# A change to a kernel

A Trainium2 kernel in raw Bass. Each change is traced through the code before it is run; then its result is given, and at the end why.

## The inputs

The reference program's inputs, by name, type and shape:

~~~text
L0_attn_x: float32 [2, 1024, 128]
L0_attn_ln_w: float32 [128]
L0_attn_ln_b: float32 [128]
L0_attn_qkv_w: float32 [384, 128]
L0_attn_qkv_b: float32 [384]
L0_attn_out_w: float32 [128, 128]
L0_attn_out_b: float32 [128]
L0_ffn_gate_w: float32 [128, 64]
L0_ffn_gate_b: float32 [64]
L0_ffn_w1: float32 [64, 128, 512]
L0_ffn_b1: float32 [64, 512]
L0_ffn_w2: float32 [64, 512, 128]
L0_ffn_b2: float32 [64, 128]
L1_attn_W_rvk: float32 [384, 128]
L1_attn_W_out: float32 [128, 128]
L1_attn_time_decay: float32 [128]
L1_attn_time_first: float32 [128]
L1_ffn_Wg: float32 [128, 8]
L1_ffn_W1: float32 [8, 128, 256]
L1_ffn_b1: float32 [8, 256]
L1_ffn_W2: float32 [8, 256, 128]
L1_ffn_b2: float32 [8, 128]
~~~

## The kernel

This version passes the check below. Parts that the changes do not touch are left out, as marked.

~~~python
from contextlib import ExitStack
import concourse.bass as bass
from concourse import mybir
ALU = mybir.AluOpType
ACT = mybir.ActivationFunctionType
AX = mybir.AxisListType.X
F32 = mybir.dt.float32
F16 = mybir.dt.float16
BF16 = mybir.dt.bfloat16
U32 = mybir.dt.uint32
P = 128
D = 128
LN_EPS = 1e-5
NORM_EPS = 1e-12
NEG_BIG = -1e38
def build(nc, x_d, ln_w_d, ln_b_d, qkv_w_d, qkv_b_d, out_w_d, out_b_d, gate_w_d, gate_b_d, w1_d, b1_d, w2_d, b2_d,
          rvk_w_d, rout_w_d, decay_d, first_d, wg_d, mw1_d, mb1_d, mw2_d, mb2_d, out_d):
    B, N, _ = x_d.shape
    T = B * N
    NT = T // P
    CH = 4
    NC = NT // CH
    BLK = CH * P
    HEADS, HD = 16, 8
    HG = 4
    NHG = HEADS // HG
    NG = NC * NHG
    KT_TILES = N // P
    VW = 16
    E0, TOPK, CAP, H0 = w1_d.shape[0], 3, 64, w1_d.shape[2]
    SLOTS = E0 * CAP
    NPAIR = E0 // 2
    E1, H1 = mw1_d.shape[0], mw1_d.shape[2]
    HC0 = H0 // P
    HC1 = H1 // P
    SCALE = float(HD) ** 0.5
    RING = 4
    ROUNDS = NPAIR // RING
    MOE_FROM = NG - 1 - ROUNDS
    PBUF = 4
    x_v = x_d.rearrange("b n d -> (b n) d").rearrange("(t p) d -> p t d", p=P)
    out_v = out_d.rearrange("b n d -> (b n) d").rearrange("(t p) d -> p t d", p=P)
    slot_in = nc.dram_tensor("slot_in", [SLOTS, D], F32, kind="Internal").ap()
    slot_out = nc.dram_tensor("slot_out", [SLOTS, D], F32, kind="Internal").ap()
    with ExitStack() as ctx:
        def sb(name, shape, dt=F32):
            return ctx.enter_context(nc.sbuf_tensor(name, shape, dt))
        def sem(name):
            return ctx.enter_context(nc.semaphore(name))
        RA = sb("region_a", [P, 11776])
        RB = sb("region_b", [P, 20480])
        def carve(region, at, words, dt=F32):
            v = region[:, at:at + words]
            return v if dt == F32 else v.bitcast(dt)
        X = carve(RA, 0, 2048).rearrange("p (t d) -> p t d", d=D)
        QKA = carve(RA, 2048, 4096).rearrange("p (s t d) -> p s t d", s=2, d=D)
        KS = carve(RA, 6144, 1024, F16).rearrange("p (n w d) -> p n w d", w=4, d=HD)
        QS = carve(RA, 7168, 1024, F16).rearrange("p (n w d) -> p n w d", w=4, d=HD)
        LG = carve(RA, 8192, 1024).rearrange("p (t e) -> p t e", e=E0)
        TMP = carve(RA, 9216, 1024)
        EQ = carve(RA, 10240, 1536, BF16).rearrange("p (k t e) -> p k t e", k=TOPK, e=E0)
        RW = 2816
# ... lines 63 to 69 left out
        KT = carve(RB, 0, 4096, F16).rearrange("p (g n) -> p g n", g=NHG)
        QT = carve(RB, 4096, 4096, F16).rearrange("p (g n) -> p g n", g=NHG)
        VA = carve(RB, 8192, 4096).rearrange("p (t h w) -> p t h w", h=HEADS, w=VW)
        PR = carve(RB, 12288, 8192).rearrange("p (a j n) -> p a j n", a=PBUF, j=HG)
        HN = carve(RB, 12288, 2048).rearrange("p (t d) -> p t d", d=D)
        XNT = carve(RB, 14336, 1024).rearrange("p (a n) -> p a n", a=2)
        HT = carve(RB, 15360, 1024).rearrange("p (a n) -> p a n", a=2)
        YG = carve(RB, 0, 6144).rearrange("p (t k d) -> p t k d", k=TOPK, d=D)
        HS = carve(RB, 14336, 2048).rearrange("p (a c n) -> p a c n", a=2, c=HC1)
        wkv = [carve(RB, 6144 + 512 * i, 512) for i in range(16)]
        KX, VX, ER, D1, D2, PM, F1, F2, EV, NU, DE, T1, RWa, RWb, OTT, _ = wkv
        RWT = [RWa, RWb]
        BASE = sb("base", [P, NT, D])
        XN = sb("xn", [P, NT, D])
        ident = sb("ident", [P, P])
        ident16 = sb("ident16", [P, P], F16)
        before = sb("before", [P, P], BF16)
        ones = sb("ones", [P, P], BF16)
        iota_e = sb("iota_e", [P, E0])
        WL = TMP.rearrange("p (j n) -> p j n", n=P)
        WT = sb("w_cols", [P, 8, P])
        SMALL = sb("small_rows", [20, P])
        COL = sb("small_cols", [P, 20])
# ... lines 93 to 96 left out
        WG = sb("wg", [P, E1])
        MB2 = sb("mb2", [E1, D])
        ST = sb("bn", [P, NT, 6])
        MV = sb("mean_var", [P, NT, 2])
        SD = sb("std", [P, NT])
        RS = sb("rstd", [P, NT])
        NQ = sb("norm2", [P, 128])
        NS = sb("norm", [P, 128])
        MX = sb("top", [P, NT, 8])
        IX = sb("top_i", [P, NT, 8], U32)
        IXF = sb("top_if", [P, NT, TOPK])
        GE = sb("gates", [P, NT, TOPK])
        GS = sb("gate_sum", [P, NT])
        POS = sb("pos", [P, TOPK, NT])
        VAL = sb("valid", [P, TOPK, NT])
        SLF = sb("slot_f", [P, TOPK, NT])
        SLG = sb("slot_gather", [P, TOPK, NT], U32)
        SLS = sb("slot_scatter", [P, TOPK, NT], U32)
        MH = sb("mask_bf", [P, NT, E0], BF16)
        MPRE = sb("mask_prefix", [P, NT, E0], BF16)
        OH = sb("heads_out", [P, NC, CH, NHG, 32])
        OTs = sb("av_out", [P, 2, BLK])
        STG = sb("staged_kqv", [P, 4096])
        KST = carve(STG, 0, 1024, F16).rearrange("p (a n) -> p a n", a=2)
        QST = carve(STG, 1024, 2048, F16).rearrange("p (a j n) -> p a j n", a=2, j=HG)
        VST = carve(STG, 3072, 1024).rearrange("p (a s j w) -> p a s j w", a=2, s=KT_TILES, j=HG)
        HB = sb("h_rows", [P, RING, H0])
        BT = sb("slot_in_t", [P, RING * P])
        HTS = XN[:].rearrange("p (i t) d -> p i (t d)", i=RING)
        Y = sb("y", [P, RING, D])
        XN2 = carve(STG, 0, 512).rearrange("p (t d) -> p t d", d=D)
        XN2T = carve(STG, 512, 1024).rearrange("p (a n) -> p a n", a=2)
        GTT = carve(STG, 1536, 1024).rearrange("p (a n) -> p a n", a=2)
        G8 = sb("g8", [P, 2, CH, E1])
        L8 = sb("l8", [P, CH, E1])
        P8 = sb("p8", [P, CH, E1])
# ... lines 133 to 136 left out
        WDEC = sb("w_decay", [P, 1])
        PP, AA, BB = (HB[:].rearrange("p i n -> p (i n)")[:, (BLK + 1) * i:(BLK + 1) * (i + 1)] for i in range(3))
        NEGW = sb("neg_w", [P, 1])
        ps = [ctx.enter_context(nc.psum_tensor(f"bank{i}", [P, 512], F32)) if i > 3 else None for i in range(8)]
        S = ctx.enter_context(nc.psum_tensor("scores", [P, HG, 512], F32))
        for i in range(4):
            ps[i] = S[:, i]
        AV = ps[4]
        LNW, LNB, DECAY, FIRST = (COL[:, 16 + i:17 + i] for i in range(4))
# ... lines 146 to 159 left out
        def chain(eng, name):
            count = [0]
            def link(ins):
                count[0] += 1
                ins.then_inc(s[name], 1)
                eng.wait_ge(s[name], count[0])
            return link
        block = ctx.enter_context(nc.Block())
        @block.sync
        def _(sp):
# ... lines 170 to 181 left out
            def load_up(m, i):
                sp.dma_start(ring_w1[i], w1_d[bass.ds(2 * m, 2)].rearrange("e p h -> p e h")).then_inc(ring_in_a[i], 16)
                for e in range(2):
                    rows = slice(CAP * e, CAP * e + CAP)
                    sp.dma_start(ring_b1[i][rows, :], b1_d[bass.ds(2 * m + e, 1)].rearrange("a n -> (a n)").partition_broadcast(CAP)
                                 ).then_inc(ring_in_a[i], 16)
            def load_down(m, i):
                sp.dma_start(ring_w2[i].rearrange("p e c d -> p e (c d)"),
                             w2_d[bass.ds(2 * m, 2)].rearrange("e (p c) d -> p e (c d)", c=HC0)).then_inc(ring_in_b[i], 16)
                for e in range(2):
                    rows = slice(CAP * e, CAP * e + CAP)
                    sp.dma_start(ring_b2[rows, i, :], b2_d[bass.ds(2 * m + e, 1)].rearrange("a n -> (a n)").partition_broadcast(CAP)
                                 ).then_inc(ring_in_b[i], 16)
            def load_slots(m, i):
                sp.dma_start(ring_in[i], slot_in[bass.ds(P * m, P)]).then_inc(ring_in_x[i], 16)
            def store_y(G):
                sp.wait_ge(s["y_sb"], G + 1)
                sp.dma_start(slot_out[bass.ds(P * RING * G, P * RING)].rearrange("(i p) d -> p i d", p=P), Y[:]).then_inc(s["y_out"], 16)
            def next_in(G):
                sp.wait_ge(s["bt_ps"], G + 1)
                for i in range(RING):
                    load_slots(RING * G + (RING + i), i)
                for i in range(RING):
                    sp.wait_ge(s["h_sb"], RING * G + (i + 1))
                    load_up(RING * G + (RING + i), i)
            sp.wait_ge(s["slots_ready"], 1)
            sp.wait_ge(s["base_done"], 2)
            for i in range(RING):
                load_up(i, i)
                load_down(i, i)
            sp.wait_ge(s["scattered"], 16 * TOPK * NT)
            for i in range(RING):
                load_slots(i, i)
# ... lines 215 to 223 left out
            store_y(ROUNDS - 1)
            sp.dma_start(MW1, mw1_d.rearrange("e p h -> p e h")).then_inc(s["mw_in"], 16)
            sp.dma_start(MW2, mw2_d.rearrange("e (c p) d -> p e c d", p=P)).then_inc(s["mw_in"], 16)
            for c in range(NC):
                sp.wait_ge(s["acc_done"], E1 * (c + 1))
                sp.dma_start(out_v[:, CH * c:CH * c + CH, :], BASE[:, CH * c:CH * c + CH, :]).then_inc(out_done[c % 2], 16)
            for a in range(2):
                sp.wait_ge(out_done[a], 16 * NC // 2)
        @block.gpsimd
        def _(pool):
            link = chain(pool, "pool_chain")
            g = nc.gpsimd
            link(g.memset(ident[:], 0.0))
            g.affine_select(out=ident[:], in_=ident[:], compare_op=ALU.not_equal, fill=1.0, base=0,
                            pattern=[[-1, P]], channel_multiplier=1).then_inc(s["const_ready"], 1)
            g.memset(HB[:], 0.0).then_inc(s["zero_ready"], 1)
            link(g.memset(ident16[:], 0.0))
            g.affine_select(out=ident16[:], in_=ident16[:], compare_op=ALU.not_equal, fill=1.0, base=0,
                            pattern=[[-1, P]], channel_multiplier=1)
            g.memset(ones[:], 1.0)
            link(g.memset(before[:], 1.0))
            g.affine_select(out=before[:], in_=before[:], compare_op=ALU.is_gt, fill=0.0, base=0,
                            pattern=[[1, P]], channel_multiplier=-1)
            g.iota(iota_e[:], [[1, E0]], base=0, channel_multiplier=0, allow_small_or_imprecise_dtypes=True)
            link(g.memset(VA, 0.0))
            g.memset(VA[:, :, :, HD:HD + 1], 1.0)
            g.memset(QST, 0.0).then_inc(s["const_ready"], 1)
            pool.wait_ge(s["xn_ready"], 1)
            pool.wait_ge(s["c_in"], 64)
            g.tensor_tensor(BASE[:], X, XN[:], ALU.add).then_inc(s["base_done"], 1)
            pool.wait_ge(s["base_done"], 1)
            g.tensor_tensor(BASE[:], BASE[:], out_b[:].unsqueeze(1).to_broadcast([P, NT, D]), ALU.add).then_inc(s["base_done"], 1)
            for c in range(NC):
                pool.wait_ge(s["hi_ready"], c + 1)
                qa = QKA[:, 0, CH * c:CH * c + CH, :].rearrange("p t (h d) -> p (t h) d", d=HD)
                g.tensor_tensor(QS[:, :, 2:4, :], qa.unsqueeze(2).to_broadcast([P, CH * HEADS, 2, HD]), QS[:, :, 0:2, :],
                                ALU.subtract).then_inc(s["lo_q"], 1)
            pool.wait_ge(s["zeroed"], 32)
            pool.wait_ge(s["slots_ready"], 1)
            for k in range(TOPK):
                for t in range(NT):
                    g.indirect_dma_start(slot_in, bass.IndirectOffsetOnAxis(SLS[:, k, t:t + 1], 0), XN[:, t, :], None,
                                         bounds_check=SLOTS - 1, oob_is_err=False).then_inc(s["scattered"], 16)
            pool.wait_ge(s["y_out"], 16 * ROUNDS)
            pool.wait_ge(s["staged"], NG)
            for c in range(NC):
                for t in range(CH * c, CH * c + CH):
                    for k in range(TOPK):
                        g.indirect_dma_start(YG[:, t, k, :], None, slot_out, bass.IndirectOffsetOnAxis(SLG[:, k, t:t + 1], 0),
                                             bounds_check=SLOTS - 1, oob_is_err=True).then_inc(gathered[c], 16)
            for c in range(NC):
                pool.wait_ge(s["d_ready"], 4 * c + 1)
                if c:
                    pool.wait_ge(s["rw_ready"], c)
                g.tensor_tensor(D2, KX, PP[:, 1:BLK + 1], ALU.subtract).then_inc(s["pool_wkv"], 1)
                pool.wait_ge(s["d_ready"], 4 * c + 3)
                g.tensor_tensor(F1, PP[:, 0:BLK], PM, ALU.subtract).then_inc(s["pool_wkv"], 1)
                pool.wait_ge(s["d_exp"], 4 * c + 2)
                g.tensor_tensor(EV, D2, VX, ALU.mult).then_inc(s["pool_wkv"], 1)
                pool.wait_ge(s["d_exp"], 4 * c + 4)
                g.tensor_tensor(T1, F2, VX, ALU.mult).then_inc(s["pool_wkv"], 1)
        @block.scalar
        def _(act):
# ... lines 287 to 310 left out
            for c in range(NC):
# ... lines 312 to 327 left out
                a.activation(KT[:, :, BLK * c:BLK * c + BLK], S[:, 0:2].rearrange("p b n -> p (b n)").bitcast(F16)
                             .rearrange("p (g n) -> p g n", g=NHG), ACT.Copy).then_inc(s["kt_sb"], 1)
            a.activation(WDEC[:], DECAY, ACT.Exp).then_inc(s["decay_exp"], 1)
            def exps(n, st, first=False):
                for h in range(2):
                    act.wait_ge(s["qk_ready"], 2 * n + (h + 1))
                    if not first and h == 0:
                        act.wait_ge(s["av_done"], n - (PBUF - 1))
                    a.activation(PR[:, st % PBUF, 2 * h:2 * h + 2, :], S[:, 2 * h:2 * h + 2, :], ACT.Exp, scale=SCALE
                                 ).then_inc(s["exp_done"], 1)
            def gelus(G):
                for i in range(RING):
                    act.wait_ge(s["h_sb"], RING * G + (i + 1))
                    a.activation(HB[:, i], HB[:, i], ACT.Gelu).then_inc(s["gelu_done"], 1)
            for st in range(KT_TILES):
                exps(st, st, first=st < PBUF)
                if st == 6:
                    act.wait_ge(s["top_ready"], 1)
                    a.activation(GE[:], GE[:], ACT.Exp).then_inc(s["gexp_ready"], 1)
            with act.Fori(1, MOE_FROM) as g:
                for st in range(KT_TILES):
# ... lines 349 to 354 left out
            for st in range(KT_TILES):
                exps(KT_TILES * (NG - 1) + st, st)
            def sqrt2(c):
                act.wait_ge(s["var2_ready"], c + 1)
                a.activation(SD[:, 0:CH], MV[:, 0:CH, 1], ACT.Sqrt).then_inc(s["std2_ready"], 1)
            def before_norm(c):
                act.wait_ge(s["ot_ps"], c + 1)
                if c:
                    act.wait_ge(s["x1_ps"], c)
                a.activation(OTT, ps[6][:], ACT.Copy).then_inc(s["ot_sb"], 1)
            def after_norm(c):
                act.wait_ge(s["xn2t_ps"], c + 1)
                if c >= 2:
                    act.wait_ge(s["up2"], E1 * HC1 * (c - 1))
                a.activation(XN2T[:, c % 2], ps[6][:], ACT.Copy).then_inc(s["xn2t_sb"], 1)
            def rvk(c):
                if c:
                    act.wait_ge(s["rw_ready"], c)
                act.wait_ge(s["rvk_ps"], 3 * c + 1)
                a.activation(KX, ps[6][:], ACT.Copy).then_inc(s["rvk_sb"], 1)
                act.wait_ge(s["rvk_ps"], 3 * c + 2)
                a.activation(VX, ps[7][:], ACT.Copy).then_inc(s["rvk_sb"], 1)
                act.wait_ge(s["l8_ready"], c + 1)
                a.activation(P8[:], L8[:], ACT.Exp).then_inc(s["p8_exp"], 1)
                act.wait_ge(s["rvk_ps"], 3 * c + 3)
                a.activation(ER, ps[6][:], ACT.Exp, scale=-1.0).then_inc(s["rvk_sb"], 1)
            def gates_cols(c):
                act.wait_ge(s["gt_ps"], c + 1)
                a.activation(GTT[0:E1, c % 2], ps[7][0:E1], ACT.Copy).then_inc(s["gt_sb"], 1)
            def wkv_exps(c):
                act.wait_ge(s["d_ready"], 4 * c + 2)
                a.activation(D1, D1, ACT.Exp).then_inc(s["d_exp"], 1)
                act.wait_ge(s["pool_wkv"], 4 * c + 1)
                a.activation(D2, D2, ACT.Exp).then_inc(s["d_exp"], 1)
                act.wait_ge(s["pool_wkv"], 4 * c + 2)
                a.activation(F1, F1, ACT.Exp).then_inc(s["d_exp"], 1)
                act.wait_ge(s["d_ready"], 4 * c + 4)
                a.activation(F2, F2, ACT.Exp).then_inc(s["d_exp"], 1)
            def relus(c, e):
                for k in range(HC1):
                    n = HC1 * (E1 * c + e) + k
                    act.wait_ge(s["up2"], n + 1)
                    if E1 * c + e >= 2 and k == 0:
                        act.wait_ge(s["down2"], E1 * c + e - 1)
                    a.activation(HS[:, e % 2, k], ps[2 * (e % 2) + k][:], ACT.Relu, bias=COL[:, HC1 * e + k:HC1 * e + k + 1]
                                 ).then_inc(s["relu_done"], 1)
            before_norm(0)
            sqrt2(0)
            after_norm(0)
            rvk(0)
            gates_cols(0)
            for c in range(NC):
                for e in range(E1):
                    relus(c, e)
                    if e == 0:
                        wkv_exps(c)
                    if c + 1 < NC:
                        if e == 2:
                            before_norm(c + 1)
                            sqrt2(c + 1)
                        if e == 4:
                            after_norm(c + 1)
                        if e == 6:
                            rvk(c + 1)
                        if e == 7:
                            gates_cols(c + 1)
        @block.vector
        def _(dve):
            link = chain(dve, "dve_chain")
            v = nc.vector
            def normalise(src, dst, i, waits=False):
                for t in range(NT):
                    if waits and t % CH == 0:
                        dve.wait_ge(x_in[t // CH], 16)
                    last = v.bn_stats(ST[:, t, :], src[:, t, :])
# ... lines 430 to 440 left out
                if dst is not HN:
                    last.then_inc(s["xn_ready"], 1)
                    dve.wait_ge(s["xn_ready"], 1)
            normalise(X, XN, 0, waits=True)
            normalise(XN, HN, 1)
            dve.wait_ge(s["c_in"], 64)
# ... lines 447 to 492 left out
            def evacuate(g):
                dve.wait_ge(s["av_done"], KT_TILES * (g + 1))
                if g >= 2:
                    dve.wait_ge(s["ep_ps"], g - 1)
                v.tensor_copy(OTs[:, g % 2], AV[:]).then_inc(s["a_evac"], 1)
            def divide(g):
                dve.wait_ge(s["ep_ps"], g + 1)
                o = ps[7][:].rearrange("p (t j w) -> p t j w", t=CH, w=32)
                sums = NQ[:, 0:CH * HG].rearrange("p (t j) -> p t j", t=CH)
                link(v.reciprocal(sums, o[:, :, :, HD]))
                for t in range(CH):
                    last = v.tensor_tensor(OH[:, g // NHG, t, g % NHG, :].rearrange("p (j d) -> p j d", d=HD), o[:, t, :, 0:HD],
                                           sums[:, t, :].unsqueeze(2).to_broadcast([P, HG, HD]), ALU.mult)
                last.then_inc(s["ep_used"], 1)
# ... lines 507 to 552 left out
            def moe_in(G):
                dve.wait_ge(s["bt_ps"], G + 1)
                if G:
                    dve.wait_ge(s["up_done"], RING * G)
                v.tensor_copy(BT[:], ps[6][:]).then_inc(s["bt_sb"], 1)
            def moe_h(G, i):
                dve.wait_ge(s["up_done"], RING * G + i + 1)
                if G:
                    dve.wait_ge(s["htr_ps"], RING * (G - 1) + i + 1)
                dve.wait_ge(ring_in_a[i], 48 * (G + 1))
                v.tensor_tensor(HB[:, i], ps[5 + i % 2][:], ring_b1[i], ALU.add).then_inc(s["h_sb"], 1)
            def moe_cols(G):
                for i in range(RING):
                    dve.wait_ge(s["htr_ps"], RING * G + i + 1)
                    if i == 0 and G:
                        dve.wait_ge(s["down_done"], G)
                    v.tensor_copy(HTS[:, i], ps[5 + i % 2][:]).then_inc(s["htr_sb"], 1)
            def moe_y(G):
                dve.wait_ge(s["down_done"], G + 1)
                if G:
                    dve.wait_ge(s["y_out"], 16 * G)
                for i in range(RING):
                    dve.wait_ge(ring_in_b[i], 48 * (G + 1))
                v.tensor_tensor(Y[:], ps[7][:].rearrange("p (i d) -> p i d", d=D), ring_b2, ALU.add).then_inc(s["y_sb"], 1)
            for g in range(1, NG):
                G = g - MOE_FROM
# ... lines 579 to 594 left out
            divide(NG - 1)
            def combine(c):
                dve.wait_ge(gathered[c], 16 * TOPK * CH)
                for k in range(TOPK):
                    for t in range(CH * c, CH * c + CH):
                        last = v.scalar_tensor_tensor(BASE[:, t, :], YG[:, t, k, :], GE[:, t, k:k + 1], BASE[:, t, :], ALU.mult, ALU.add)
                    link(last)
            def x1_norm(c):
                chunk = slice(CH * c, CH * c + CH)
                dve.wait_ge(s["x1_ps"], c + 1)
                xs = BASE[:, chunk, :]
                v.tensor_tensor(xs, xs, ps[7][:].rearrange("p (t d) -> p t d", d=D), ALU.add).then_inc(s["x1_sb"], 1)
                dve.wait_ge(s["x1_sb"], c + 1)
                for t in range(CH):
                    last = v.bn_stats(ST[:, t, :], BASE[:, CH * c + t, :])
                link(last)
                for t in range(CH):
                    last = v.bn_aggr(MV[:, t, :], ST[:, t, :])
                link(last)
                v.tensor_scalar(MV[:, 0:CH, 1], MV[:, 0:CH, 1], LN_EPS, None, ALU.add).then_inc(s["var2_ready"], 1)
                dve.wait_ge(s["std2_ready"], c + 1)
                link(v.reciprocal(RS[:, 0:CH], SD[:, 0:CH]))
                if c:
                    dve.wait_ge(s["xn2t_ps"], c)
                for t in range(CH):
                    last = v.tensor_scalar(XN2[:, t, :], BASE[:, CH * c + t, :], MV[:, t, 0:1], RS[:, t:t + 1], ALU.subtract, ALU.mult)
                last.then_inc(s["xn2_ready"], 1)
            def gates(c):
                dve.wait_ge(s["lg2_ps"], c + 1)
                lg = ps[7][:, 0:CH * E1].rearrange("p (t e) -> p t e", e=E1)
                link(v.tensor_reduce(S4[:], lg, AX, ALU.max))
                v.tensor_tensor(L8[:], lg, S4[:].unsqueeze(2).to_broadcast([P, CH, E1]), ALU.subtract).then_inc(s["l8_ready"], 1)
                dve.wait_ge(s["p8_exp"], c + 1)
                link(v.tensor_reduce(S4[:], P8[:], AX, ALU.add))
                link(v.reciprocal(S4[:], S4[:]))
                link(v.tensor_tensor(P8[:], P8[:], S4[:].unsqueeze(2).to_broadcast([P, CH, E1]), ALU.mult))
                for t in range(CH):
                    last = v.max(M8[:, t, :], P8[:, t, :])
                link(last)
                for t in range(CH):
                    last = v.max_index(I8[:, t, :], M8[:, t, :], P8[:, t, :])
                link(last)
                link(v.tensor_copy(I8F[:], I8[:, :, 0:2]))
                g8 = G8[:, c % 2]
                iota = iota_e[:, 0:E1].unsqueeze(1).to_broadcast([P, CH, E1])
                v.tensor_tensor(g8, iota, I8F[:, :, 0:1].to_broadcast([P, CH, E1]), ALU.is_equal)
                link(v.tensor_tensor(L8[:], iota, I8F[:, :, 1:2].to_broadcast([P, CH, E1]), ALU.is_equal))
                link(v.tensor_tensor(g8, g8, L8[:], ALU.add))
                v.tensor_tensor(g8, g8, P8[:], ALU.mult).then_inc(s["g_ready"], 1)
            def time_mix(c):
                scan = v.tensor_tensor_scan
                dve.wait_ge(s["rvk_sb"], 3 * c + 3)
                for st, first in ((PP, NEG_BIG), (AA, 0.0), (BB, 0.0)):
                    if (c * BLK) % N == 0:
                        last = v.memset(st[:, 0:1], first)
                    else:
                        last = v.tensor_copy(st[:, 0:1], st[:, BLK:BLK + 1])
                link(last)
                now, new = slice(0, BLK), slice(1, BLK + 1)
                scan(PP[:, new], NEGW[:].to_broadcast([P, BLK]), KX, PP[:, 0:1], ALU.add, ALU.max).then_inc(s["d_ready"], 1)
                dve.wait_ge(s["d_ready"], 4 * c + 1)
                v.scalar_tensor_tensor(D1, PP[:, now], NEGW[:], PP[:, new], ALU.add, ALU.subtract).then_inc(s["d_ready"], 1)
                v.scalar_tensor_tensor(PM, KX, FIRST, PP[:, now], ALU.add, ALU.max).then_inc(s["d_ready"], 1)
                dve.wait_ge(s["d_ready"], 4 * c + 3)
                v.scalar_tensor_tensor(F2, KX, FIRST, PM, ALU.add, ALU.subtract).then_inc(s["d_ready"], 1)
            def time_mix_out(c):
                scan = v.tensor_tensor_scan
                now, new = slice(0, BLK), slice(1, BLK + 1)
                dve.wait_ge(s["d_exp"], 4 * c + 2)
                scan(BB[:, new], D1, D2, BB[:, 0:1], ALU.mult, ALU.add)
                dve.wait_ge(s["pool_wkv"], 4 * c + 3)
                link(scan(AA[:, new], D1, EV, AA[:, 0:1], ALU.mult, ALU.add))
                dve.wait_ge(s["d_exp"], 4 * c + 4)
                v.tensor_tensor(NU, F1, AA[:, now], ALU.mult)
                link(v.tensor_tensor(DE, F1, BB[:, now], ALU.mult))
                link(v.tensor_tensor(DE, DE, F2, ALU.add))
                dve.wait_ge(s["pool_wkv"], 4 * c + 4)
                v.tensor_tensor(NU, NU, T1, ALU.add)
                link(v.scalar_tensor_tensor(DE, ER, 1.0, DE, ALU.add, ALU.mult))
                link(v.reciprocal(DE, DE))
                if c >= 2:
                    dve.wait_ge(s["fin_ps"], c - 1)
                v.tensor_tensor(RWT[c % 2], NU, DE, ALU.mult).then_inc(s["rw_ready"], 1)
            def accumulate(c, e):
                dve.wait_ge(s["down2"], E1 * c + e + 1)
                for t in range(CH):
                    y = BASE[:, CH * c + t, :]
                    last = v.scalar_tensor_tensor(y, ps[4 + e % 2][:, D * t:D * t + D], G8[:, c % 2, t, e:e + 1], y, ALU.mult, ALU.add)
                last.then_inc(s["acc_done"], 1)
                dve.wait_ge(s["acc_done"], E1 * c + e + 1)
            def mixed(c):
                dve.wait_ge(s["fin_ps"], c + 1)
                xs = BASE[:, CH * c:CH * c + CH, :]
                v.tensor_tensor(xs, xs, ps[6][:].rearrange("p (t d) -> p t d", d=D), ALU.add).then_inc(s["fin_sb"], 1)
                dve.wait_ge(s["fin_sb"], c + 1)
            dve.wait_ge(s["decay_exp"], 1)
            link(v.tensor_scalar(NEGW[:], WDEC[:], -1.0, None, ALU.mult))
            combine(0)
            x1_norm(0)
            gates(0)
            for c in range(NC):
                time_mix(c)
                for e in range(E1):
                    accumulate(c, e)
                    if e == 0:
                        time_mix_out(c)
                    if e == 2:
                        mixed(c)
                    if c + 1 < NC:
                        if e == 1:
                            combine(c + 1)
                        if e == 2:
                            x1_norm(c + 1)
                        if e == 5:
                            gates(c + 1)
        @block.tensor
        def _(pe):
            mm, tr = nc.tensor.matmul, nc.tensor.transpose
# ... lines 713 to 719 left out
            def turn(c):
                for src, bank, done, freed in ((XN, c % 2, "xnt_ps", "xnt_sb"), (HN, 2 + c % 2, "hnt_ps", "ht_sb")):
                    if src is HN:
                        pe.wait_ge(s["hn_ready"], c + 1)
                    if c >= 2:
                        pe.wait_ge(s[freed], c - 1)
                    for j in range(CH):
                        last = tr(ps[bank][:, P * j:P * j + P], src[:, CH * c + j, :], ident[:])
                    last.then_inc(s[done], 1)
            def project(c):
                pe.wait_ge(s["ht_sb"], c + 1)
                for j in range(CH):
# ... lines 732 to 734 left out
                    mm(ps[4 + t % 3][:, 0:3 * D], HT[:, c % 2, P * j:P * j + P], WT[:, 0:3].rearrange("p j n -> p (j n)"),
                       start=True, stop=True).then_inc(s["qkv_ps"], 1)
                pe.wait_ge(s["xnt_sb"], c + 1)
                if c:
# ... lines 739 to 750 left out
            pe.wait_ge(s["const_ready"], 2)
            pe.wait_ge(s["ht_sb"], NC)
            for c in range(NC):
                for src, bank, lo, ready, done, freed in ((KS, 0, "lo_k", "hi_ready", "kt_ps", "kt_sb"),
# ... lines 755 to 765 left out
            def scores(n, st, a, h, first=False, new=None):
                if new is not None:
                    pe.wait_ge(s["staged"], new)
                if not first:
                    pe.wait_ge(s["exp_done"], 2 * n + (h - 1))
                for j in (2 * h, 2 * h + 1):
                    last = mm(S[:, j], KST[:, a, P * st:P * st + P], QST[:, a, j, :], start=True, stop=True)
                last.then_inc(s["qk_ready"], 1)
            def values(n, st, a, half, g=None):
                if half == 0:
                    pe.wait_ge(s["exp_done"], 2 * n + 2)
                    if g is not None:
                        pe.wait_ge(s["a_evac"], g)
                cols = slice(BLK // 2 * half, BLK // 2 * (half + 1))
                for j in range(HG):
                    last = mm(AV[32 * j:32 * j + VW, cols], VST[:, a, st, j, :], PR[:, st % PBUF, j, cols],
                              start=(st == 0 and half == 0), stop=(st == KT_TILES - 1), skip_group_check=True)
                if half:
                    last.then_inc(s["av_done"], 1)
            def tokens_out(g, a, y=None):
                pe.wait_ge(s["a_evac"], g)
                if y is not None:
                    pe.wait_ge(s["y_sb"], y)
                for t in range(CH):
                    last = tr(ps[7][:, P * t:P * t + P], OTs[:, 1 - a, P * t:P * t + P], ident[:])
                last.then_inc(s["ep_ps"], 1)
            def slots_in(G, first):
                for i in range(RING):
                    pe.wait_ge(ring_in_x[i], 16 * G + 16)
                if not first:
                    pe.wait_ge(s["htr_sb"], RING * G)
                for i in range(RING):
                    last = tr(ps[6][:, P * i:P * i + P], ring_in[i], ident[:])
                last.then_inc(s["bt_ps"], 1)
            def up(G, i):
                pe.wait_ge(ring_in_a[i], 48 * G + 48)
                pe.wait_ge(s["bt_sb"], G + 1)
                if i >= 2:
                    pe.wait_ge(s["h_sb"], RING * G + (i - 1))
                if i == 0:
                    pe.wait_ge(s["bt_sb"], G + 1)
                for e in range(2):
                    last = mm(ps[5 + i % 2][CAP * e:CAP * e + CAP, :], BT[:, P * i + CAP * e:P * i + CAP * e + CAP], ring_w1[i][:, e, :],
                              start=True, stop=True)
                last.then_inc(s["up_done"], 1)
            def hidden(G, i):
                pe.wait_ge(s["gelu_done"], RING * G + (i + 1))
                if i < 2:
                    pe.wait_ge(s["h_sb"], RING * G + (i + 3))
                else:
                    pe.wait_ge(s["htr_sb"], RING * G + (i - 1))
                cols = HB[:, i].rearrange("p (m c) -> p c m", c=HC0)
                for c in range(HC0):
                    last = tr(ps[5 + i % 2][:, P * c:P * c + P], cols[:, c, :], ident[:])
                last.then_inc(s["htr_ps"], 1)
            def down(G, g):
                pe.wait_ge(s["ep_used"], g)
                for i in range(RING):
                    pe.wait_ge(s["htr_sb"], RING * G + (i + 1))
                    pe.wait_ge(ring_in_b[i], 48 * G + 48)
                    for c in range(HC0):
                        for e in range(2):
                            last = mm(ps[7][CAP * e:CAP * e + CAP, D * i:D * i + D],
                                      HTS[:, i, P * c + CAP * e:P * c + CAP * e + CAP], ring_w2[i][:, e, c, :],
                                      start=(c == 0), stop=(c == HC0 - 1), skip_group_check=True)
                last.then_inc(s["down_done"], 1)
            def counts():
                pe.wait_ge(s["mask_ready"], 1)
                for h in range(2):
                    rows = slice(NT // 2 * h, NT // 2 * (h + 1))
                    mm(ps[5 + h][:], before[:], MH[:, rows, :].rearrange("p t e -> p (t e)"), start=True, stop=False)
                    last = mm(ps[5 + h][:], ones[:], MPRE[:, rows, :].rearrange("p t e -> p (t e)"), start=False, stop=True)
                last.then_inc(s["count_ready"], 1)
            def group(g, a, first=False, last=False, G=None, first_G=False, H=None, y=None, count=False):
                for st in range(KT_TILES):
# ... lines 841 to 865 left out
                    if G is not None:
# ... lines 867 to 878 left out
                        if 6 <= st <= 7:
                            hidden(G, st - 4)
            pe.wait_ge(s["kt_sb"], NC)
            pe.wait_ge(s["qt_sb"], NC)
            pe.wait_ge(s["lg_sb"], NC)
            scores(0, 0, 0, 0, first=True, new=1)
            scores(0, 0, 0, 1, first=True)
# ... lines 886 to 899 left out
            for half in range(2):
                values(KT_TILES * NG - 1, KT_TILES - 1, 1, half)
            tokens_out(NG, 0, y=ROUNDS)
            def attention_out(c):
                pe.wait_ge(s["ep_used"], NHG * (c + 1))
                if c:
                    pe.wait_ge(s["xn2t_sb"], c)
                for t in range(CH):
                    last = tr(ps[6][:, P * t:P * t + P], OH[:, c, t].rearrange("p g w -> p (g w)"), ident[:])
                last.then_inc(s["ot_ps"], 1)
                pe.wait_ge(s["ot_sb"], c + 1)
                if c:
                    pe.wait_ge(s["gt_sb"], c)
                else:
                    pe.wait_ge(s["ep_used"], NG)
                for t in range(CH):
                    last = mm(ps[7][:, P * t:P * t + P], OTT[:, P * t:P * t + P], WT[:, 3, :], start=True, stop=True)
                last.then_inc(s["x1_ps"], 1)
            def normed(c):
                pe.wait_ge(s["xn2_ready"], c + 1)
                for t in range(CH):
                    last = tr(ps[6][:, P * t:P * t + P], XN2[:, t, :], ident[:])
                last.then_inc(s["xn2t_ps"], 1)
            def mix_in(c):
                pe.wait_ge(s["xn2t_sb"], c + 1)
                for t in range(CH):
                    last = mm(ps[7][:, E1 * t:E1 * t + E1], XN2T[:, c % 2, P * t:P * t + P], WG[:], start=True, stop=True)
                last.then_inc(s["lg2_ps"], 1)
                for n, (j, bank) in enumerate(((6, 6), (5, 7), (4, 6))):
                    if n == 1:
                        pe.wait_ge(s["l8_ready"], c + 1)
                    if n == 2:
                        pe.wait_ge(s["rvk_sb"], 3 * c + 1)
                    mm(ps[bank][:], WT[:, j, :], XN2T[:, c % 2, :], start=True, stop=True).then_inc(s["rvk_ps"], 1)
            def gates_out(c):
                pe.wait_ge(s["g_ready"], c + 1)
                pe.wait_ge(s["rvk_sb"], 3 * c + 2)
                for t in range(CH):
                    last = tr(ps[7][0:E1, P * t:P * t + P], G8[:, c % 2, t, :], ident[:])
                last.then_inc(s["gt_ps"], 1)
            def up2(c, e):
                for k in range(HC1):
                    n = HC1 * (E1 * c + e) + k
                    if n >= 4:
                        pe.wait_ge(s["relu_done"], n - 3)
                    mm(ps[2 * (e % 2) + k][:], MW1[:, e, P * k:P * k + P], XN2T[:, c % 2, :], start=True, stop=True).then_inc(s["up2"], 1)
            def down2(c, e):
                n = E1 * c + e
                pe.wait_ge(s["relu_done"], HC1 * (n + 1))
                if n >= 2:
                    pe.wait_ge(s["acc_done"], n - 1)
                for t in range(CH):
                    for k in range(HC1):
                        last = mm(ps[4 + e % 2][:, D * t:D * t + D], HS[:, e % 2, k, P * t:P * t + P], MW2[:, e, k, :],
                                  start=(k == 0), stop=(k == HC1 - 1))
                last.then_inc(s["down2"], 1)
            def finish(c):
                pe.wait_ge(s["rw_ready"], c + 1)
                pe.wait_ge(s["gt_sb"], c + 1)
                pe.wait_ge(s["rvk_sb"], 3 * c + 3)
                for t in range(CH):
                    cols = slice(P * t, P * t + P)
                    mm(ps[6][:, cols], RWT[c % 2][:, cols], WT[:, 7, :], start=True, stop=False)
                    last = mm(ps[6][:, cols], GTT[0:E1, c % 2, cols], MB2[:], start=False, stop=True)
                last.then_inc(s["fin_ps"], 1)
            pe.wait_ge(s["l1_in"], 32)
            attention_out(0)
            normed(0)
            mix_in(0)
            gates_out(0)
            pe.wait_ge(s["mw_in"], 32)
            for c in range(NC):
                up2(c, 0)
                for e in range(E1):
                    if e + 1 < E1:
                        up2(c, e + 1)
                    down2(c, e)
                    if e == 1:
                        finish(c)
                    if c + 1 < NC:
                        if e == 2:
                            pe.wait_ge(s["fin_sb"], c + 1)
                            attention_out(c + 1)
                        if e == 4:
                            normed(c + 1)
                        if e == 5:
                            mix_in(c + 1)
                        if e == 7:
                            gates_out(c + 1)
_INS = ["L0_attn_x", "L0_attn_ln_w", "L0_attn_ln_b", "L0_attn_qkv_w", "L0_attn_qkv_b", "L0_attn_out_w", "L0_attn_out_b",
        "L0_ffn_gate_w", "L0_ffn_gate_b", "L0_ffn_w1", "L0_ffn_b1", "L0_ffn_w2", "L0_ffn_b2", "L1_attn_W_rvk", "L1_attn_W_out",
        "L1_attn_time_decay", "L1_attn_time_first", "L1_ffn_Wg", "L1_ffn_W1", "L1_ffn_b1", "L1_ffn_W2", "L1_ffn_b2"]
def kernel(**inputs):
# ... lines 993 to 997 left out
    for name in _INS:
        a = np.ascontiguousarray(inputs[name])
        arrays[f"in_{name}"] = a
        args.append(nc.dram_tensor(f"in_{name}", a.shape, mybir.dt.from_np(a.dtype), kind="ExternalInput").ap())
    args.append(nc.dram_tensor("out_0", inputs["L0_attn_x"].shape, F32, kind="ExternalOutput").ap())
# ... lines 1003 to 1005 left out
~~~

## The check

Each version is built for the chip and then run in the instruction-level simulator with its race detector on. The run must end, and the outputs must be finite and agree with the reference within bounds. A version can fail by a data race, a semaphore race, a deadlock, NaN or inf, wrong values, a read of memory that it has not written, or a refusal by the build. The simulator fills memory that was never written with NaN and refuses most reads of bytes that still belong to an earlier tile.

## Change 1, to the kernel above

~~~diff
--- before.py
+++ after.py
@@ -367,25 +367,27 @@
                 if c >= 2:
                     act.wait_ge(s["up2"], E1 * HC1 * (c - 1))
                 a.activation(XN2T[:, c % 2], ps[6][:], ACT.Copy).then_inc(s["xn2t_sb"], 1)
-            def rvk(c):
+            def keys(c):
                 if c:
                     act.wait_ge(s["rw_ready"], c)
                 act.wait_ge(s["rvk_ps"], 3 * c + 1)
                 a.activation(KX, ps[6][:], ACT.Copy).then_inc(s["rvk_sb"], 1)
+                act.wait_ge(s["l8_ready"], c + 1)
+                a.activation(P8[:], L8[:], ACT.Exp).then_inc(s["p8_exp"], 1)
+            def values_receptance(c):
                 act.wait_ge(s["rvk_ps"], 3 * c + 2)
                 a.activation(VX, ps[7][:], ACT.Copy).then_inc(s["rvk_sb"], 1)
-                act.wait_ge(s["l8_ready"], c + 1)
-                a.activation(P8[:], L8[:], ACT.Exp).then_inc(s["p8_exp"], 1)
                 act.wait_ge(s["rvk_ps"], 3 * c + 3)
                 a.activation(ER, ps[6][:], ACT.Exp, scale=-1.0).then_inc(s["rvk_sb"], 1)
             def gates_cols(c):
                 act.wait_ge(s["gt_ps"], c + 1)
                 a.activation(GTT[0:E1, c % 2], ps[7][0:E1], ACT.Copy).then_inc(s["gt_sb"], 1)
-            def wkv_exps(c):
+            def state_exps(c):
                 act.wait_ge(s["d_ready"], 4 * c + 2)
                 a.activation(D1, D1, ACT.Exp).then_inc(s["d_exp"], 1)
                 act.wait_ge(s["pool_wkv"], 4 * c + 1)
                 a.activation(D2, D2, ACT.Exp).then_inc(s["d_exp"], 1)
+            def output_exps(c):
                 act.wait_ge(s["pool_wkv"], 4 * c + 2)
                 a.activation(F1, F1, ACT.Exp).then_inc(s["d_exp"], 1)
                 act.wait_ge(s["d_ready"], 4 * c + 4)
@@ -401,23 +403,39 @@
             before_norm(0)
             sqrt2(0)
             after_norm(0)
-            rvk(0)
-            gates_cols(0)
-            for c in range(NC):
+            keys(0)
+            relus(0, 0)
+            values_receptance(0)
+            for c in range(NC):
+                x = c + 1
                 for e in range(E1):
-                    relus(c, e)
-                    if e == 0:
-                        wkv_exps(c)
-                    if c + 1 < NC:
+                    if e + 1 < E1:
+                        relus(c, e + 1)
+                    elif x < NC:
+                        relus(x, 0)
+                    if c == 0:
+                        if e == 0:
+                            gates_cols(0)
+                        if e == 1:
+                            state_exps(0)
                         if e == 2:
-                            before_norm(c + 1)
-                            sqrt2(c + 1)
+                            output_exps(0)
+                    if x < NC:
+                        if e == 0:
+                            before_norm(x)
+                        if e == 2:
+                            sqrt2(x)
+                        if e == 3:
+                            after_norm(x)
                         if e == 4:
-                            after_norm(c + 1)
+                            keys(x)
+                        if e == 5:
+                            values_receptance(x)
                         if e == 6:
-                            rvk(c + 1)
+                            state_exps(x)
+                            gates_cols(x)
                         if e == 7:
-                            gates_cols(c + 1)
+                            output_exps(x)
         @block.vector
         def _(dve):
             link = chain(dve, "dve_chain")
@@ -612,6 +630,7 @@
                     last = v.bn_aggr(MV[:, t, :], ST[:, t, :])
                 link(last)
                 v.tensor_scalar(MV[:, 0:CH, 1], MV[:, 0:CH, 1], LN_EPS, None, ALU.add).then_inc(s["var2_ready"], 1)
+            def x1_scale(c):
                 dve.wait_ge(s["std2_ready"], c + 1)
                 link(v.reciprocal(RS[:, 0:CH], SD[:, 0:CH]))
                 if c:
@@ -619,11 +638,12 @@
                 for t in range(CH):
                     last = v.tensor_scalar(XN2[:, t, :], BASE[:, CH * c + t, :], MV[:, t, 0:1], RS[:, t:t + 1], ALU.subtract, ALU.mult)
                 last.then_inc(s["xn2_ready"], 1)
-            def gates(c):
+            def gates_in(c):
                 dve.wait_ge(s["lg2_ps"], c + 1)
                 lg = ps[7][:, 0:CH * E1].rearrange("p (t e) -> p t e", e=E1)
                 link(v.tensor_reduce(S4[:], lg, AX, ALU.max))
                 v.tensor_tensor(L8[:], lg, S4[:].unsqueeze(2).to_broadcast([P, CH, E1]), ALU.subtract).then_inc(s["l8_ready"], 1)
+            def gates(c):
                 dve.wait_ge(s["p8_exp"], c + 1)
                 link(v.tensor_reduce(S4[:], P8[:], AX, ALU.add))
                 link(v.reciprocal(S4[:], S4[:]))
@@ -657,13 +677,15 @@
                 v.scalar_tensor_tensor(PM, KX, FIRST, PP[:, now], ALU.add, ALU.max).then_inc(s["d_ready"], 1)
                 dve.wait_ge(s["d_ready"], 4 * c + 3)
                 v.scalar_tensor_tensor(F2, KX, FIRST, PM, ALU.add, ALU.subtract).then_inc(s["d_ready"], 1)
-            def time_mix_out(c):
+            def time_mix_states(c):
                 scan = v.tensor_tensor_scan
-                now, new = slice(0, BLK), slice(1, BLK + 1)
+                new = slice(1, BLK + 1)
                 dve.wait_ge(s["d_exp"], 4 * c + 2)
                 scan(BB[:, new], D1, D2, BB[:, 0:1], ALU.mult, ALU.add)
                 dve.wait_ge(s["pool_wkv"], 4 * c + 3)
                 link(scan(AA[:, new], D1, EV, AA[:, 0:1], ALU.mult, ALU.add))
+            def time_mix_out(c):
+                now = slice(0, BLK)
                 dve.wait_ge(s["d_exp"], 4 * c + 4)
                 v.tensor_tensor(NU, F1, AA[:, now], ALU.mult)
                 link(v.tensor_tensor(DE, F1, BB[:, now], ALU.mult))
@@ -691,22 +713,38 @@
             link(v.tensor_scalar(NEGW[:], WDEC[:], -1.0, None, ALU.mult))
             combine(0)
             x1_norm(0)
+            x1_scale(0)
+            gates_in(0)
             gates(0)
             for c in range(NC):
-                time_mix(c)
+                x = c + 1
                 for e in range(E1):
                     accumulate(c, e)
-                    if e == 0:
-                        time_mix_out(c)
-                    if e == 2:
+                    if c == 0:
+                        if e == 0:
+                            time_mix(0)
+                        if e == 1:
+                            time_mix_states(0)
+                        if e == 2:
+                            time_mix_out(0)
+                    if x < NC:
+                        if e == 0:
+                            combine(x)
+                        if e == 1:
+                            x1_norm(x)
+                        if e == 2:
+                            x1_scale(x)
+                        if e == 4:
+                            gates_in(x)
+                        if e == 5:
+                            gates(x)
+                            time_mix(x)
+                        if e == 6:
+                            time_mix_states(x)
+                        if e == 7:
+                            time_mix_out(x)
+                    if e == (2 if c else 7):
                         mixed(c)
-                    if c + 1 < NC:
-                        if e == 1:
-                            combine(c + 1)
-                        if e == 2:
-                            x1_norm(c + 1)
-                        if e == 5:
-                            gates(c + 1)
         @block.tensor
         def _(pe):
             mm, tr = nc.tensor.matmul, nc.tensor.transpose
@@ -900,13 +938,16 @@
             for half in range(2):
                 values(KT_TILES * NG - 1, KT_TILES - 1, 1, half)
             tokens_out(NG, 0, y=ROUNDS)
-            def attention_out(c):
+            def attention_cols(c):
                 pe.wait_ge(s["ep_used"], NHG * (c + 1))
                 if c:
-                    pe.wait_ge(s["xn2t_sb"], c)
+                    pe.wait_ge(s["rvk_sb"], 3 * c)
+                if c >= 2:
+                    pe.wait_ge(s["fin_sb"], c - 1)
                 for t in range(CH):
                     last = tr(ps[6][:, P * t:P * t + P], OH[:, c, t].rearrange("p g w -> p (g w)"), ident[:])
                 last.then_inc(s["ot_ps"], 1)
+            def attention_out(c):
                 pe.wait_ge(s["ot_sb"], c + 1)
                 if c:
                     pe.wait_ge(s["gt_sb"], c)
@@ -917,20 +958,24 @@
                 last.then_inc(s["x1_ps"], 1)
             def normed(c):
                 pe.wait_ge(s["xn2_ready"], c + 1)
+                if c >= 2:
+                    pe.wait_ge(s["fin_sb"], c)
                 for t in range(CH):
                     last = tr(ps[6][:, P * t:P * t + P], XN2[:, t, :], ident[:])
                 last.then_inc(s["xn2t_ps"], 1)
-            def mix_in(c):
+            def rvk(c, j, bank):
+                mm(ps[bank][:], WT[:, j, :], XN2T[:, c % 2, :], start=True, stop=True).then_inc(s["rvk_ps"], 1)
+            def logits_keys(c):
                 pe.wait_ge(s["xn2t_sb"], c + 1)
                 for t in range(CH):
                     last = mm(ps[7][:, E1 * t:E1 * t + E1], XN2T[:, c % 2, P * t:P * t + P], WG[:], start=True, stop=True)
                 last.then_inc(s["lg2_ps"], 1)
-                for n, (j, bank) in enumerate(((6, 6), (5, 7), (4, 6))):
-                    if n == 1:
-                        pe.wait_ge(s["l8_ready"], c + 1)
-                    if n == 2:
-                        pe.wait_ge(s["rvk_sb"], 3 * c + 1)
-                    mm(ps[bank][:], WT[:, j, :], XN2T[:, c % 2, :], start=True, stop=True).then_inc(s["rvk_ps"], 1)
+                rvk(c, 6, 6)
+            def values_receptance(c):
+                pe.wait_ge(s["l8_ready"], c + 1)
+                rvk(c, 5, 7)
+                pe.wait_ge(s["rvk_sb"], 3 * c + 1)
+                rvk(c, 4, 6)
             def gates_out(c):
                 pe.wait_ge(s["g_ready"], c + 1)
                 pe.wait_ge(s["rvk_sb"], 3 * c + 2)
@@ -963,29 +1008,41 @@
                     last = mm(ps[6][:, cols], GTT[0:E1, c % 2, cols], MB2[:], start=False, stop=True)
                 last.then_inc(s["fin_ps"], 1)
             pe.wait_ge(s["l1_in"], 32)
+            attention_cols(0)
             attention_out(0)
             normed(0)
-            mix_in(0)
-            gates_out(0)
+            logits_keys(0)
             pe.wait_ge(s["mw_in"], 32)
-            for c in range(NC):
-                up2(c, 0)
+            up2(0, 0)
+            values_receptance(0)
+            for c in range(NC):
+                x = c + 1
                 for e in range(E1):
                     if e + 1 < E1:
                         up2(c, e + 1)
+                    elif x < NC:
+                        up2(x, 0)
                     down2(c, e)
-                    if e == 1:
+                    if c == 0 and e == 0:
+                        gates_out(0)
+                    if x < NC:
+                        if e == 0:
+                            attention_cols(x)
+                        if e == 1:
+                            attention_out(x)
+                    if e == 2 and c:
                         finish(c)
-                    if c + 1 < NC:
-                        if e == 2:
-                            pe.wait_ge(s["fin_sb"], c + 1)
-                            attention_out(c + 1)
+                    if x < NC:
+                        if e == 3:
+                            normed(x)
                         if e == 4:
-                            normed(c + 1)
+                            logits_keys(x)
                         if e == 5:
-                            mix_in(c + 1)
-                        if e == 7:
-                            gates_out(c + 1)
+                            values_receptance(x)
+                        if e == 6:
+                            gates_out(x)
+                    if e == 7 and c == 0:
+                        finish(0)
 _INS = ["L0_attn_x", "L0_attn_ln_w", "L0_attn_ln_b", "L0_attn_qkv_w", "L0_attn_qkv_b", "L0_attn_out_w", "L0_attn_out_b",
         "L0_ffn_gate_w", "L0_ffn_gate_b", "L0_ffn_w1", "L0_ffn_b1", "L0_ffn_w2", "L0_ffn_b2", "L1_attn_W_rvk", "L1_attn_W_out",
         "L1_attn_time_decay", "L1_attn_time_first", "L1_ffn_Wg", "L1_ffn_W1", "L1_ffn_b1", "L1_ffn_W2", "L1_ffn_b2"]
~~~

### Trace

1. Hunks in diff order.
- ACT helpers: `rvk` splits into `keys` (KX, P8 from ps[6]) and `values_receptance` (VX from ps[7], ER from ps[6]). `wkv_exps` splits into `state_exps` (D1, D2) and `output_exps` (F1, F2).
- ACT schedule: `relus` moves one expert ahead, and layer work for `x = c + 1` spreads over e.
- DVE helpers: `x1_scale`, `gates_in` and `time_mix_states` are cut out of their parents.
- DVE schedule: `time_mix` for x moves into the loop of c, and `mixed(c)` goes to `e == (2 if c else 7)`, touching BASE, ps[6], `fin_ps` and `fin_sb`.
- PE helpers: `attention_cols` waits on `rvk_sb` and `fin_sb`, `normed` gains a `fin_sb` wait, and `mix_in` splits in two.
- PE schedule: `up2` runs an expert ahead across chunks, `finish(0)` moves to the end of c=0, and later ones go to e=2.
- The sync and gpsimd blocks have no hunk.

2. Constants. X has 2048 words of D=128, so NT=16 and NC=4. Columns 0 to 15 of COL hold `HC1 * e + k`, and four banks hold two experts of `up2`, so HC1=2 and E1=8.

3. Does the new prologue deadlock? PE issues `logits_keys(0)`, `up2(0, 0)`, `values_receptance(0)`. The last waits `l8_ready` 1, from DVE `gates_in(0)`, and `rvk_sb` 1, from ACT `keys(0)`. ACT then runs `relus(0, 0)`, needing `up2` 1 and 2, which PE issued before its wait. ACT copies VX and ER, giving `rvk_sb` 3. DVE `gates(0)` needs `p8_exp` 1, the last act of `keys(0)`. The prologue advances.

4. Loop c=0, e=0 to 2.
- e=0: PE `down2(0, 0)` needs `relu_done` 2; `gates_out(0)` needs `g_ready` 1 and `rvk_sb` 2; `attention_cols(1)` needs `rvk_sb` 3. ACT runs `relus(0, 1)`, `gates_cols(0)`, `before_norm(1)`. DVE runs `accumulate(0, 0)`, `time_mix(0)`, `combine(1)`.
- e=1: PE `attention_out(1)` needs `ot_sb` 2 and `gt_sb` 1. ACT `state_exps(0)` needs `d_ready` 2 and `pool_wkv` 1. DVE `time_mix_states(0)` needs `d_exp` 2 and `pool_wkv` 3, then `x1_norm(1)` needs `x1_ps` 2.
- e=2: ACT `output_exps(0)` precedes `sqrt2(1)`; DVE `time_mix_out(0)` takes `d_exp` 4, then `x1_scale(1)` takes `std2_ready` 2.
Each producer lies earlier in its own queue, so no cycle appears here.

5. Banks 6 and 7 over chunk 1. `attention_cols(1)` overwrites ps[6] after ER(0), by `rvk_sb` 3. `normed(1)` overwrites it after OTT was copied, by `ot_sb` 2 in `attention_out(1)`. `logits_keys(1)` overwrites ps[7] after `x1_norm(1)` read it, since `xn2_ready` 2 follows that read. `values_receptance(1)` rewrites ps[7] after `l8_ready` 2 and ps[6] after `rvk_sb` 4. These close on those waits.

6. Can `finish(0)` at e=7 overwrite ps[6] before ER(1) reads it? On `rvk_sb` it waits only `pe.wait_ge(s["rvk_sb"], 3 * c + 3)`, that is 3, while ER(1) brings the count to 6. Before it PE ran `down2(0, 7)`, which waits `relu_done` 16. ACT issues `relus(0, 7)` at e=6, after `values_receptance(1)` at e=5, and the Trainium skill gives ScalarE's queue as strict FIFO. The read therefore precedes the write, through `pe.wait_ge(s["relu_done"], HC1 * (n + 1))`.

7. Buffers reused by chunk 1's state work. `keys(1)` waits `rw_ready` 1, after DVE has waited `pool_wkv` 4, so Pool's reads of VX and DVE's reads of ER, KX and F2 for chunk 0 are past. Pool's D2 for chunk 1 also waits `rw_ready` 1. `time_mix(1)` follows `time_mix_out(0)` on DVE, and its PP rewrite follows Pool's F1 through `pool_wkv`. RWT[1] and GTT[:, 1] are the other halves from those `finish(0)` still needs. RWT[0] returns only in `time_mix_out(2)`, which waits `fin_ps` 1; GTT[:, 0] returns after `gates_out(2)`, later on PE than `finish(0)`. These close.

8. Who waits for `mixed(0)` now? DVE at c=0, e=7 runs `accumulate(0, 7)`, then `time_mix_out(1)`, then, through `if e == (2 if c else 7):`, `mixed(0)`. `accumulate` ends with `last.then_inc(s["acc_done"], 1)`, so `acc_done` reaches 8 before `mixed(0)` is issued. `mixed(0)` writes `xs = BASE[:, CH * c:CH * c + CH, :]`, rows 0 to 3, and increments `fin_sb`.

The other reader of those rows is the output store on sync: `sp.wait_ge(s["acc_done"], E1 * (c + 1))`, value 8 for c=0, then the DMA from `BASE[:, CH * c:CH * c + CH, :]` to `out_v`. Formerly `mixed(0)` ran at e=2, between accumulations 3 and 4, so count 8 covered it. Now count 8 comes before it.

Does some other wait hold the store back? The lines printed between `store_y(ROUNDS - 1)` and the store are two weight loads and this one wait. The preceding `store_y` waits `y_sb` from layer 0. None mentions `fin_sb`. In the other direction, `mixed(0)` waits only `fin_ps` 1, which PE raises after `finish(0)`; it has no wait on `out_done`. So the DMA read of BASE rows 0 to 3 and the DVE write of the same bytes are ordered by nothing, on every schedule. If the store reads first, chunk 0 also lacks the time-mix output and the gated bias.

9. Later chunks. For c=1, `attention_cols(2)` waits `rvk_sb` 6 and `fin_sb` 1, which `mixed(0)` supplies at the end of DVE's c=0 loop. `finish(1)` at e=2 follows `attention_out(2)`'s `ot_sb` 3. `normed(2)` waits `fin_sb` 2, and `mixed(1)` at DVE e=2 follows `x1_scale(2)`, whose `std2_ready` 3 needs neither. The middle trip c=2 has the same shape. For c=3, x=4 skips the new work, and `finish(3)` meets `rw_ready` 4, made in c=2. For these chunks `mixed(c)` precedes `acc_done` 8(c+1), so their stores are covered.

10. Weighing. The waits traced show no deadlock ahead of the stores, and the bank and buffer reuses checked are ordered. The fault is certain: the store of chunk 0 is released by `acc_done` 8 while `mixed(0)` still has to write those rows. The race detector should report it where the two accesses meet, before the final comparison could show chunk 0 wrong. The forecast is a data race on BASE.

Verdict before the run: it fails with a data race (chance of passing: 3 in 100).

### Result

The version failed with a data race.

~~~text
RaceCondition: Single-core race (core 0)
READ(g8) without proper synchronization with prior op WRITE(g8) which is DVE instruction #557, but this READ is only synchronized with DVE instructions through #556.
Prior Instruction I-2375 : DVE TensorTensor wait:S[dve_chain]>=83 out=[dt.float32@g8_set:[[64, 128], [1, 32]]] in=[dt.float32@g8_set:[[64, 128], [1, 32]], dt.float32@p8_set:[[32, 128], [1, 32]]] op=AluOpType.mult  update:S[g_ready]++1
Current Instruction I-2377 : DVE TensorScalarPtr wait:S[down2]>=1 out=[dt.float32@base_set:[[2048, 128], [1, 128]]] in=[dt.float32@bank4_set:[[512, 128], [1, 128]], dt.float32@g8_set:[[64, 128], [1, 1]], dt.float32@base_set:[[2048, 128], [1, 128]]] op0=AluOpType.mult reverse0=False op1=AluOpType.add reverse1=False apply_transpose=False is_tensor_scalar_addr=False is_scalar_tensor_tensor=True is_tensor_tensor_scan=False negate_second_output=False 
~~~

## Trying a fix

The message names two DVE instructions: I-2375, the last multiply of `gates(0)`, writes `g8` and raises `g_ready`; I-2377, the first `scalar_tensor_tensor` of `accumulate(0, 0)`, reads `g8` after waiting only `down2` 1. I-2375 is DVE #557, and the reader is covered through #556. The change moved `time_mix(0)` from before `accumulate(0, 0)` to behind it; its `link(last)` had waited for a later DVE instruction and so covered the write. A repair must make DVE wait for that write. `g_ready` already counts it, and a wait inside `gates` serves every caller; later chunks still have `time_mix(x)` after `gates(x)`. Step 8 found a second fault: the store of chunk 0 goes at `acc_done` 8, before `mixed(0)`; it needs `fin_sb` too.

~~~diff
--- before.py
+++ after.py
@@ -227,4 +227,5 @@
             for c in range(NC):
                 sp.wait_ge(s["acc_done"], E1 * (c + 1))
+                sp.wait_ge(s["fin_sb"], c + 1)
                 sp.dma_start(out_v[:, CH * c:CH * c + CH, :], BASE[:, CH * c:CH * c + CH, :]).then_inc(out_done[c % 2], 16)
             for a in range(2):
@@ -662,4 +663,5 @@
                 link(v.tensor_tensor(g8, g8, L8[:], ALU.add))
                 v.tensor_tensor(g8, g8, P8[:], ALU.mult).then_inc(s["g_ready"], 1)
+                dve.wait_ge(s["g_ready"], c + 1)
             def time_mix(c):
                 scan = v.tensor_tensor_scan
~~~

`g_ready` is raised once per chunk, so the new DVE wait for `c + 1` is met by the instruction before it. The store now waits for all eight accumulations and for `mixed(c)`, in either order; `mixed` depends on no store, so no cycle arises. The other moved reads and the reuse of banks 6 and 7 appear ordered. What remains is a conflict hidden in a left-out line. Chance of passing: 88 in 100.

The patched version passed the check.

The pass confirms that the two waits together satisfy the check, but tests neither alone; the patched version was not run on a chip. The patch cures both faults. For later chunks both waits are redundant.

## Why change 1 failed

Before the change the order also came through PE: `gates_out(0)`, which waits `g_ready` 1, preceded `down2(0, 0)`. It now follows, so that path is gone too. By the Trainium skill's VectorE page, program order on one engine does not make a read after a write safe without a semaphore.

That page measures stale per-partition scalar operands on trn2 between two consecutive DVE operations. Here only `down2` separates them, so a chip could read stale gates; not run. For the store on BASE, a count covers only writes made before its increment.

The trace in hindsight. The forecast of a data race was right, but by another cause: step 8 chose BASE, while the message stops on `g8`. Step 8's fault is real in the printed lines. The patched version removes it with the `fin_sb` wait; the failing run stopped earlier and did not test it.

Step 1 has `keys` take P8 from ps[6]; the code computes P8 from L8, and only KX comes from that bank. The slip does not touch the forecast. Step 4 listed `accumulate(0, 0)` beside `gates_out(0)` and checked only for cycles, never who orders the gates it reads. Step 10 says "The fault is certain" of BASE, which holds, yet it ranks no earlier one; `accumulate(0, 0)` comes first.

To carry over. When a change moves a consumer next to its producer on VectorE, or moves another engine's wait past the signal the consumer uses, check that some wait at or before the consumer on its own engine still implies the producer's completion.
